# A change to a kernel

A Trainium2 kernel in Tile for eight cores. Each change is traced through the code before it is run; then its result is given, and at the end why.

## The inputs

From the reference program:

~~~python
kernel_name = 'mk_seq_preln_d1_jaxref_r4_a450f1'
~~~

The reference program's inputs, by name, type and shape, before any split over the cores:

~~~text
L0_attn_x: bfloat16 [8, 1024, 256]
L0_attn_ln1_w: bfloat16 [256]
L0_attn_ln1_b: bfloat16 [256]
L0_attn_q_w: bfloat16 [256, 256]
L0_attn_q_b: bfloat16 [256]
L0_attn_k_w: bfloat16 [256, 256]
L0_attn_k_b: bfloat16 [256]
L0_attn_v_w: bfloat16 [256, 256]
L0_attn_v_b: bfloat16 [256]
L0_attn_o_w: bfloat16 [256, 256]
L0_attn_o_b: bfloat16 [256]
L0_attn_ln2_w: bfloat16 [256]
L0_attn_ln2_b: bfloat16 [256]
L0_attn_fc_w: bfloat16 [1024, 256]
L0_attn_fc_b: bfloat16 [1024]
L0_attn_proj_w: bfloat16 [256, 1024]
L0_attn_proj_b: bfloat16 [256]
L0_ffn_W1: bfloat16 [256, 1024]
L0_ffn_b1: bfloat16 [1024]
L0_ffn_W2: bfloat16 [1024, 256]
L0_ffn_b2: bfloat16 [256]
~~~

## The kernel

This version passes the check below.

~~~python
import concourse.libnrt as L
from concourse import mybir
from concourse.masks import make_block_diagonal, make_identity
ACT = mybir.ActivationFunctionType
ALU = mybir.AluOpType
BF = mybir.dt.bfloat16
F32 = mybir.dt.float32
EPS = 1e-5
NG = 4
def input_shard_spec():
    return {"L0_attn_x": (("core_a", "core_b", "hbm"), None, None)}
def kernel(tc, ins, outs):
    nc = tc.nc
    V, S, PL, PE, SY = nc.vector, nc.scalar, nc.gpsimd, nc.tensor, nc.sync
    x, out = ins["L0_attn_x"], outs[0]
    g = {k[3:]: v for k, v in ins.items()}
    outv = out[:, :, :].rearrange("r (p t) c -> p r t c", p=128)
    xv = x[0, :, :].rearrange("(p t) c -> p t c", p=128)
    from contextlib import ExitStack
    with ExitStack() as es:
        cp = es.enter_context(tc.sbuf_pool(name="const", bufs=1))
        wk = es.enter_context(tc.sbuf_pool(name="work", bufs=1))
        ps = es.enter_context(tc.psum_pool(name="psum", bufs=1))
        def psT(shape):
            return ps.tile(shape, BF, name="psT", tag="T", bufs=2)
        def psM(shape):
            return ps.tile(shape, F32, name="psM", tag="mm", bufs=4)
        def psA(shape):
            return ps.tile(shape, F32, name="psA", tag="acc", bufs=2)
        xg = [cp.tile([128, 2, 256], BF, name=f"x{i}") for i in range(NG)]
        for i in range(NG):
            SY.dma_start(out=xg[i][:], in_=xv[:, 2 * i : 2 * i + 2, :])
        raw = {}
        def load_w(eng, name, key, a):
            t = cp.tile([128, a, g[key].shape[1]], BF, name=f"raw_{name}")
            eng.dma_start(out=t[:], in_=g[key][:, :].rearrange("(a p) c -> p a c", p=128))
            raw[name] = t
        load_w(S, "k", "attn_k_w", 2)
        load_w(S, "q", "attn_q_w", 2)
        load_w(S, "v", "attn_v_w", 2)
        load_w(S, "o", "attn_o_w", 2)
        rows = cp.tile([28, 128], BF, name="rows")
        r0 = 0
        for key in ("attn_ln1_w", "attn_ln1_b", "attn_q_b", "attn_v_b", "attn_ln2_w", "attn_ln2_b", "attn_fc_b", "ffn_b1"):
            n = g[key].shape[0] // 128
            PL.dma_start(out=rows[r0 : r0 + n, :], in_=g[key][:].rearrange("(a c) -> a c", c=128))
            r0 += n
        kb2 = cp.tile([2, 256], BF, name="kb2")
        V.memset(kb2[:], 1.0)
        S.dma_start(out=kb2[0:1, :], in_=g["attn_k_b"][:].rearrange("(a c) -> a c", a=1))
        vb1 = cp.tile([1, 256], BF, name="vb1")
        S.dma_start(out=vb1[:], in_=g["attn_v_b"][:].rearrange("(a c) -> a c", a=1))
        qbr = cp.tile([1, 256], BF, name="qbr")
        S.dma_start(out=qbr[:], in_=g["attn_q_b"][:].rearrange("(a c) -> a c", a=1))
        qb2 = cp.tile([2, 256], BF, name="qb2")
        V.memset(qb2[:], 1.0)
        V.tensor_copy(out=qb2[0:1, :].rearrange("p (d h) -> p d h", d=16), in_=qbr[:].rearrange("p (h d) -> p d h", d=16))
        bro = {}
        for key in ("attn_o_b", "attn_proj_b", "ffn_b2"):
            t = cp.tile([128, 256], BF, name=f"b_{key}")
            SY.dma_start(out=t[:], in_=g[key][:].partition_broadcast(128))
            bro[key] = t
        load_w(SY, "fc", "attn_fc_w", 8)
        load_w(SY, "p", "attn_proj_w", 2)
        load_w(SY, "w1", "ffn_W1", 2)
        load_w(SY, "w2", "ffn_W2", 8)
        ident = cp.tile([128, 128], BF, name="ident")
        make_identity(nc, ident[:])
        Kbd = [cp.tile([128, 32, 128], BF, name=f"Kbd{j}") for j in range(2)]
        Qbd = [cp.tile([128, 32, 128], BF, name=f"Qbd{j}") for j in range(2)]
        Va = [cp.tile([128, 32, 17], BF, name=f"Va{j}") for j in range(2)]
        for j in range(2):
            (V if j else PL).memset(Kbd[j][:].bitcast(F32), 0.0)
            (V if j else PL).memset(Qbd[j][:].bitcast(F32), 0.0)
            V.memset(Va[j][:, :, 16:17], 1.0)
        ones = cp.tile([128, 128], BF, name="ones")
        V.memset(ones[:], 1.0)
        nh = cp.tile([128, 2], F32, name="nh")
        V.memset(nh[:], -0.5)
        cbias = cp.tile([128, 2], F32, name="cbias")
        V.memset(cbias[:, 0:1], EPS * EPS / (1.0 + EPS))
        V.memset(cbias[:, 1:2], -1.0)
        cols = cp.tile([128, 28], F32, name="cols")
        pc = psT([128, 28])
        PE.transpose(pc[:], rows[:], ident[0:28, 0:28])
        V.tensor_copy(out=cols[:], in_=pc[:])
        w1s = cp.tile([128, 2], F32, name="w1s")
        V.tensor_scalar(w1s[:], cols[:, 0:2], (1.0 + EPS) ** -0.5, None, ALU.mult)
        w2c, b2c = cols[:, 8:10], cols[:, 10:12]
        fcb, ffb = cols[:, 12:20], cols[:, 20:28]
        wT = {}
        def trans_small(name, eng):
            p = psT([128, 2, 256])
            for cc in range(2):
                for oc in range(2):
                    PE.transpose(p[:, cc, oc * 128 : oc * 128 + 128], raw[name][:, oc, cc * 128 : cc * 128 + 128], ident[:])
            t = cp.tile([128, 2, 256], BF, name=f"wT_{name}")
            if name == "q":
                for cc in range(2):
                    V.tensor_copy(out=t[:, cc, :].rearrange("p (d h) -> p h d", d=16), in_=p[:, cc, :].rearrange("p (h d) -> p h d", d=16))
            elif eng is S:
                S.activation(t[:], p[:], ACT.Copy)
            else:
                V.tensor_copy(out=t[:], in_=p[:])
            wT[name] = t
        zg = [None] * NG
        mv1 = [None] * NG
        y0b = [None] * NG
        xpb = [None] * NG
        xnT = [wk.tile([128, 2, 512], BF, name=f"xnT{h}") for h in range(2)]
        scr = {n: [nc.dram_tensor(f"scr_{n}{i}", [256, 256], BF) for i in range(NG)] for n in "kqva"}
        def row(t):
            return t[:, :].rearrange("(p a) c -> p a c", a=2)
        def stats(src, tag):
            mv = wk.tile([128, 2, 2], F32, name=f"mv{tag}")
            for t in range(2):
                st = wk.tile([128, 6], F32, name="st", tag="st", bufs=4)
                V.bn_stats(out=st[:], in_=src[:, t, :])
                V.bn_aggr(out=mv[:, t, :], in_=st[:])
            return mv
        def rstd_pool(mv, tag):
            ve = wk.tile([128, 2], F32, name=f"ve{tag}")
            PL.tensor_scalar(ve[:], mv[:, :, 1], EPS, None, ALU.add)
            r = wk.tile([128, 2], F32, name=f"r{tag}")
            PL.tensor_tensor(r[:], ve[:], nh[:], ALU.pow)
            return r
        def norm(eng, dst, src, mv, r):
            for t in range(2):
                eng.tensor_scalar(dst[:, t, :], src[:, t, :], mv[:, t, 0:1], r[:, t : t + 1], ALU.subtract, ALU.mult)
        def trans_z(z):
            p = psT([128, 2, 256])
            for cc in range(2):
                for t in range(2):
                    PE.transpose(p[:, cc, t * 128 : t * 128 + 128], z[:, t, cc * 128 : cc * 128 + 128], ident[:])
            return p
        def phase_a(i):
            mv = stats(xg[i], f"a{i}")
            mv1[i] = mv
            lv = wk.tile([128, 2], F32, name=f"lv{i}")
            S.activation(lv[:], mv[:, :, 1], ACT.Ln, bias=cbias[:, 0:1])
            r1 = wk.tile([128, 2], F32, name=f"r1{i}")
            S.activation(r1[:], lv[:], ACT.Exp, scale=-0.5)
            z = wk.tile([128, 2, 256], BF, name=f"z{i}")
            norm(V, z, xg[i], mv, r1)
            zg[i] = z
            p = trans_z(z)
            h, o = i // 2, (i % 2) * 256
            S.activation(xnT[h][:, 0, o : o + 256], p[:, 0, :], ACT.Identity, bias=cols[:, 2:3], scale=w1s[:, 0:1])
            V.tensor_scalar(xnT[h][:, 1, o : o + 256], p[:, 1, :], w1s[:, 1:2], cols[:, 3:4], ALU.mult, ALU.add)
            sl = i % 2
            def proj3(name, brow):
                pp = psM([128, 2, 256])
                for t in range(2):
                    PE.matmul(pp[:, t, :], ones[0 : brow.shape[0], :], brow[:], start=True, stop=False)
                    for cc in range(2):
                        PE.matmul(pp[:, t, :], xnT[h][:, cc, o + t * 128 : o + t * 128 + 128], wT[name][:, cc, :], start=False, stop=cc == 1)
                return pp
            for name, brow in (("k", kb2), ("q", qb2), ("v", vb1)):
                pp = proj3(name, brow)
                r = wk.tile([128, 2, 256], BF, name=f"tm_{name}", tag=f"tm_{name}", bufs=2)
                if name != "v":
                    ek = wk.tile([128, 2, 256], BF, name="ek", tag="ek", bufs=2)
                    S.activation(ek[:], pp[:], ACT.Exp, bias=cbias[:, 1:2])
                    V.scalar_tensor_tensor(r[:], ek[:], 1.0, pp[:], ALU.min, ALU.max)
                else:
                    S.activation(r[:], pp[:], ACT.Copy)
                SY.dma_start(out=row(scr[name][i]), in_=r[:])
                if name == "v":
                    SY.dma_start(out=Va[sl][:, :, 0:16], in_=scr["v"][i][:, :].rearrange("(k u) (h e) -> (u h) k e", u=8, h=16))
                else:
                    dst = Kbd if name == "k" else Qbd
                    src = scr[name][i][:, :].rearrange("(k u) (h d) -> u h k d", u=8, h=16)
                    for u in range(8):
                        SY.dma_start(out=dst[sl][u * 16 : u * 16 + 16, :, u * 16 : u * 16 + 16], in_=src[u])
        at = [None] * NG
        def attn(i):
            sl = i % 2
            ao = wk.tile([128, 32, 16], BF, name="ao", tag="ao", bufs=2)
            for hf in range(2):
                kvp = psM([128, 16, 17])
                for k in range(16):
                    PE.matmul(kvp[:, k, :], Kbd[sl][:, hf * 16 + k, :], Va[sl][:, hf * 16 + k, :], start=True, stop=True)
                kvs = wk.tile([128, 16, 17], BF, name="kvs", tag="kvs", bufs=2)
                S.activation(kvs[:], kvp[:], ACT.Copy)
                op = psM([128, 16, 17])
                for k in range(16):
                    PE.matmul(op[:, k, :], Qbd[sl][:, hf * 16 + k, :], kvs[:, k, :], start=True, stop=True)
                rd = wk.tile([128, 16, 1], F32, name="rd", tag="rd", bufs=2)
                V.reciprocal(rd[:], op[:, :, 16:17])
                V.tensor_tensor(ao[:, hf * 16 : hf * 16 + 16, :], op[:, :, 0:16], rd[:].broadcast_to([128, 16, 16]), ALU.mult)
            SY.dma_start(out=scr["a"][i][:, :].rearrange("(k u) (h e) -> (u h) k e", u=8, h=16), in_=ao[:])
            t = wk.tile([128, 2, 256], BF, name=f"at{i}")
            SY.dma_start(out=t[:], in_=row(scr["a"][i]))
            at[i] = t
        trans_small("k", V)
        trans_small("q", V)
        trans_small("v", S)
        phase_a(0)
        phase_a(1)
        trans_small("o", S)
        def bc(t):
            return t[:].rearrange("p (a c) -> p a c", a=1).broadcast_to([128, 2, 256])
        def prep(i):
            r0_ = rstd_pool(mv1[i], f"y{i}")
            y = wk.tile([128, 2, 256], BF, name="yy", tag="yy", bufs=2)
            norm(PL, y, xg[i], mv1[i], r0_)
            yb = wk.tile([128, 2, 256], BF, name=f"y0b{i}")
            PL.tensor_tensor(yb[:], y[:], bc(bro["attn_o_b"]), ALU.add)
            y0b[i] = yb
            xp = wk.tile([128, 2, 256], BF, name=f"xpb{i}")
            PL.tensor_tensor(xp[:], xg[i][:], bc(bro["attn_proj_b"]), ALU.add)
            xpb[i] = xp
        prep(0)
        prep(1)
        fcT = cp.tile([128, 2, 1024], BF, name="fcT")
        for cc in range(2):
            p = psT([128, 8, 128])
            for hc in range(8):
                PE.transpose(p[:, hc, :], raw["fc"][:, hc, cc * 128 : cc * 128 + 128], ident[:])
            V.tensor_copy(out=fcT[:, cc, :], in_=p[:].rearrange("p a b -> p (a b)"))
        pT = cp.tile([128, 8, 256], BF, name="pT")
        for hh in range(2):
            p = psT([128, 4, 256])
            for hc in range(4):
                for cc in range(2):
                    PE.transpose(p[:, hc, cc * 128 : cc * 128 + 128], raw["p"][:, cc, (hh * 4 + hc) * 128 : (hh * 4 + hc) * 128 + 128], ident[:])
            S.activation(pT[:, hh * 4 : hh * 4 + 4, :], p[:], ACT.Copy)
        x1 = [None] * NG
        xx = [None] * NG
        z2T = [None] * NG
        hT = [None] * NG
        x3 = [None] * NG
        x3b = [None] * NG
        z3T = [None] * NG
        fT = [None] * NG
        def o_stage(i):
            h, o = i // 2, (i % 2) * 256
            p = trans_z(at[i])
            aT = wk.tile([128, 2, 256], BF, name="aT", tag="aT", bufs=2)
            V.tensor_copy(out=aT[:], in_=p[:])
            op = psA([128, 2, 256])
            for t in range(2):
                for j in range(2):
                    PE.matmul(op[:, t, :], aT[:, j, t * 128 : t * 128 + 128], wT["o"][:, j, :], start=j == 0, stop=j == 1)
            a = wk.tile([128, 2, 256], BF, name=f"x1{i}")
            V.tensor_tensor(a[:], op[:], y0b[i][:], ALU.add)
            x1[i] = a
            mv = stats(a, f"b{i}")
            r = rstd_pool(mv, f"b{i}")
            z = wk.tile([128, 2, 256], BF, name="zb", tag="zb", bufs=2)
            norm(V, z, a, mv, r)
            s = wk.tile([128, 2, 256], BF, name=f"xx{i}")
            PL.tensor_tensor(s[:], a[:], xpb[i][:], ALU.add)
            xx[i] = s
            p = trans_z(z)
            t_ = wk.tile([128, 2, 256], BF, name=f"z2T{i}")
            S.activation(t_[:, 0, :], p[:, 0, :], ACT.Identity, bias=b2c[:, 0:1], scale=w2c[:, 0:1])
            V.tensor_scalar(t_[:, 1, :], p[:, 1, :], w2c[:, 1:2], b2c[:, 1:2], ALU.mult, ALU.add)
            z2T[i] = t_
        def up(wt, zt, bias, func, tag, i):
            hdst = wk.tile([128, 8, 256], BF, name=f"{tag}{i}")
            for hp in range(4):
                p = psM([128, 2, 256])
                for u in range(2):
                    hc = hp * 2 + u
                    for cc in range(2):
                        PE.matmul(p[:, u, :], wt[:, cc, hc * 128 : hc * 128 + 128], zt[:, cc, :], start=cc == 0, stop=cc == 1)
                for u in range(2):
                    hc = hp * 2 + u
                    S.activation(hdst[:, hc, :], p[:, u, :], func, bias=bias[:, hc : hc + 1])
            return hdst
        def down(wt, ht):
            p = psA([128, 2, 256])
            for t in range(2):
                for hc in range(8):
                    PE.matmul(p[:, t, :], ht[:, hc, t * 128 : t * 128 + 128], wt[:, hc, :], start=hc == 0, stop=hc == 7)
            return p
        def fc(i):
            hT[i] = up(fcT, z2T[i], fcb, ACT.Gelu, "hT", i)
        def proj(i):
            p = down(pT, hT[i])
            a = wk.tile([128, 2, 256], BF, name=f"x3{i}")
            V.tensor_tensor(a[:], p[:], xx[i][:], ALU.add)
            mv = stats(a, f"c{i}")
            r = rstd_pool(mv, f"c{i}")
            z = wk.tile([128, 2, 256], BF, name="zc", tag="zc", bufs=2)
            norm(V, z, a, mv, r)
            s = wk.tile([128, 2, 256], BF, name=f"x3b{i}")
            PL.tensor_tensor(s[:], a[:], bc(bro["ffn_b2"]), ALU.add)
            x3b[i] = s
            p = trans_z(z)
            t_ = wk.tile([128, 2, 256], BF, name=f"z3T{i}")
            V.tensor_copy(out=t_[:], in_=p[:])
            z3T[i] = t_
        def ffn1(i):
            fT[i] = up(raw["w1"], z3T[i], ffb, ACT.Relu, "fT", i)
        ot = [wk.tile([128, 2, 256], BF, name=f"ot{i}") for i in range(NG)]
        def ffn2(i):
            p = down(raw["w2"], fT[i])
            V.tensor_tensor(ot[i][:], p[:], x3b[i][:], ALU.add)
        attn(0)
        phase_a(2)
        prep(2)
        attn(1)
        phase_a(3)
        prep(3)
        o_stage(0)
        attn(2)
        o_stage(1)
        attn(3)
        o_stage(2)
        o_stage(3)
        for i in range(NG):
            fc(i)
        for i in range(NG):
            proj(i)
        for i in range(NG):
            ffn1(i)
        for i in range(NG):
            ffn2(i)
        every = [cp.tile([128, 8, 2, 256], BF, name=f"every{i}") for i in range(NG)]
        with tc.collective(replica_groups=[list(range(8))], shared_outs=[e[:] for e in every], sems=NG) as cc:
            for arm in tc.SwitchCoreId([mybir.EngineType.Pool, mybir.EngineType.SP], n=128):
                rank = arm.logical % 8
                root = arm.logical - rank
                def phys(r):
                    return L.PhysicalAddress.from_phys(L.logical_to_physical_core_id(root + r, arm.node_id_4), node_id=arm.node_id_4)
                rp = phys(0)
                if rank == 0:
                    cc.wait_entry_barrier(synchronizes=[])
                    nm = sum(bin(L.get_dma_mask_from_physical(phys(r).phys, rp.phys)).count("1") for r in range(1, 8))
                    for i in range(NG):
                        SY.dma_start(out=outv[:, 0, 2 * i : 2 * i + 2, :], in_=ot[i][:])
                        cc.wait_inc(cc.sems[i], nm, acquire=[every[i][:]])
                        SY.dma_start(out=outv[:, 1:8, 2 * i : 2 * i + 2, :], in_=every[i][:, 1:8, :, :])
                else:
                    m = L.get_dma_mask_from_physical(arm.pa.phys, rp.phys)
                    for i in range(NG):
                        cc.remote_dma(every[i][:, rank, :, :], ot[i][:], remote_sem=cc.sems[i], pid=rp.pnc, routing_id=rp.rid, dma_engine_mask=m)
~~~

## The check

Each version is built for the chip and then run in the instruction-level simulator with its race detector on. The run must end, and the outputs must be finite and agree with the reference within bounds. A version can fail by a data race, a semaphore race, a deadlock, NaN or inf, wrong values, a read of memory that it has not written, or a refusal by the build. The simulator fills memory that was never written with NaN and refuses most reads of bytes that still belong to an earlier tile. Tile gives a tile its slot at its first write; tiles of one tag take their slots in the order in which the code first writes them, while other ready work may be reordered; a deadlock over slots is found when the kernel is built.

## Change 1, to the kernel above

~~~diff
--- before.py
+++ after.py
@@ -36,18 +36,26 @@
             eng.dma_start(out=t[:], in_=g[key][:, :].rearrange("(a p) c -> p a c", p=128))
             raw[name] = t
         load_w(S, "k", "attn_k_w", 2)
+        load_w(S, "v", "attn_v_w", 2)
         load_w(S, "q", "attn_q_w", 2)
-        load_w(S, "v", "attn_v_w", 2)
-        load_w(S, "o", "attn_o_w", 2)
-        rows = cp.tile([28, 128], BF, name="rows")
-        r0 = 0
-        for key in ("attn_ln1_w", "attn_ln1_b", "attn_q_b", "attn_v_b", "attn_ln2_w", "attn_ln2_b", "attn_fc_b", "ffn_b1"):
-            n = g[key].shape[0] // 128
-            PL.dma_start(out=rows[r0 : r0 + n, :], in_=g[key][:].rearrange("(a c) -> a c", c=128))
-            r0 += n
-        kb2 = cp.tile([2, 256], BF, name="kb2")
-        V.memset(kb2[:], 1.0)
-        S.dma_start(out=kb2[0:1, :], in_=g["attn_k_b"][:].rearrange("(a c) -> a c", a=1))
+        rows = {}
+        def load_rows(eng, name, keys):
+            n = sum(g[k].shape[0] // 128 for k in keys)
+            t = cp.tile([n, 128], BF, name=f"rows_{name}")
+            r0 = 0
+            for key in keys:
+                m = g[key].shape[0] // 128
+                eng.dma_start(out=t[r0 : r0 + m, :], in_=g[key][:].rearrange("(a c) -> a c", c=128))
+                r0 += m
+            rows[name] = t
+        load_rows(PL, "a", ("attn_ln1_w", "attn_ln1_b"))
+        def brow(name, key):
+            t = cp.tile([2, 256], BF, name=name)
+            V.memset(t[:], 1.0)
+            src = g[key][:].rearrange("(a c) -> a c", a=1)
+            return t, src
+        kb2, src = brow("kb2", "attn_k_b")
+        S.dma_start(out=kb2[0:1, :], in_=src)
         vb1 = cp.tile([1, 256], BF, name="vb1")
         S.dma_start(out=vb1[:], in_=g["attn_v_b"][:].rearrange("(a c) -> a c", a=1))
         qbr = cp.tile([1, 256], BF, name="qbr")
@@ -55,13 +63,15 @@
         qb2 = cp.tile([2, 256], BF, name="qb2")
         V.memset(qb2[:], 1.0)
         V.tensor_copy(out=qb2[0:1, :].rearrange("p (d h) -> p d h", d=16), in_=qbr[:].rearrange("p (h d) -> p d h", d=16))
+        load_w(SY, "o", "attn_o_w", 2)
+        load_w(SY, "fc", "attn_fc_w", 8)
+        load_w(SY, "p", "attn_proj_w", 2)
         bro = {}
         for key in ("attn_o_b", "attn_proj_b", "ffn_b2"):
             t = cp.tile([128, 256], BF, name=f"b_{key}")
             SY.dma_start(out=t[:], in_=g[key][:].partition_broadcast(128))
             bro[key] = t
-        load_w(SY, "fc", "attn_fc_w", 8)
-        load_w(SY, "p", "attn_proj_w", 2)
+        load_rows(SY, "b", ("attn_ln2_w", "attn_ln2_b", "attn_fc_b", "ffn_b1"))
         load_w(SY, "w1", "ffn_W1", 2)
         load_w(SY, "w2", "ffn_W2", 8)
         ident = cp.tile([128, 128], BF, name="ident")
@@ -69,25 +79,24 @@
         Kbd = [cp.tile([128, 32, 128], BF, name=f"Kbd{j}") for j in range(2)]
         Qbd = [cp.tile([128, 32, 128], BF, name=f"Qbd{j}") for j in range(2)]
         Va = [cp.tile([128, 32, 17], BF, name=f"Va{j}") for j in range(2)]
+        V.memset(Kbd[0][:].bitcast(F32), 0.0)
+        PL.memset(Qbd[0][:].bitcast(F32), 0.0)
         for j in range(2):
-            (V if j else PL).memset(Kbd[j][:].bitcast(F32), 0.0)
-            (V if j else PL).memset(Qbd[j][:].bitcast(F32), 0.0)
             V.memset(Va[j][:, :, 16:17], 1.0)
         ones = cp.tile([128, 128], BF, name="ones")
         V.memset(ones[:], 1.0)
-        nh = cp.tile([128, 2], F32, name="nh")
-        V.memset(nh[:], -0.5)
-        cbias = cp.tile([128, 2], F32, name="cbias")
-        V.memset(cbias[:, 0:1], EPS * EPS / (1.0 + EPS))
-        V.memset(cbias[:, 1:2], -1.0)
-        cols = cp.tile([128, 28], F32, name="cols")
-        pc = psT([128, 28])
-        PE.transpose(pc[:], rows[:], ident[0:28, 0:28])
-        V.tensor_copy(out=cols[:], in_=pc[:])
+        cbias = cp.tile([128, 1], F32, name="cbias")
+        V.memset(cbias[:], -1.0)
+        def columns(name):
+            n = rows[name].shape[0]
+            t = cp.tile([128, n], F32, name=f"cols_{name}")
+            p = psT([128, n])
+            PE.transpose(p[:], rows[name][:], ident[0:n, 0:n])
+            V.tensor_copy(out=t[:], in_=p[:])
+            return t
+        ca = columns("a")
         w1s = cp.tile([128, 2], F32, name="w1s")
-        V.tensor_scalar(w1s[:], cols[:, 0:2], (1.0 + EPS) ** -0.5, None, ALU.mult)
-        w2c, b2c = cols[:, 8:10], cols[:, 10:12]
-        fcb, ffb = cols[:, 12:20], cols[:, 20:28]
+        V.tensor_scalar(w1s[:], ca[:, 0:2], (1.0 + EPS) ** -0.5, None, ALU.mult)
         wT = {}
         def trans_small(name, eng):
             p = psT([128, 2, 256])
@@ -118,11 +127,9 @@
                 V.bn_stats(out=st[:], in_=src[:, t, :])
                 V.bn_aggr(out=mv[:, t, :], in_=st[:])
             return mv
-        def rstd_pool(mv, tag):
-            ve = wk.tile([128, 2], F32, name=f"ve{tag}")
-            PL.tensor_scalar(ve[:], mv[:, :, 1], EPS, None, ALU.add)
+        def rstd_pool(mv, tag, eps=EPS):
             r = wk.tile([128, 2], F32, name=f"r{tag}")
-            PL.tensor_tensor(r[:], ve[:], nh[:], ALU.pow)
+            PL.tensor_scalar(r[:], mv[:, :, 1], eps, -0.5, ALU.add, ALU.pow)
             return r
         def norm(eng, dst, src, mv, r):
             for t in range(2):
@@ -136,17 +143,14 @@
         def phase_a(i):
             mv = stats(xg[i], f"a{i}")
             mv1[i] = mv
-            lv = wk.tile([128, 2], F32, name=f"lv{i}")
-            S.activation(lv[:], mv[:, :, 1], ACT.Ln, bias=cbias[:, 0:1])
-            r1 = wk.tile([128, 2], F32, name=f"r1{i}")
-            S.activation(r1[:], lv[:], ACT.Exp, scale=-0.5)
+            r1 = rstd_pool(mv, f"a{i}", EPS * EPS / (1.0 + EPS))
             z = wk.tile([128, 2, 256], BF, name=f"z{i}")
             norm(V, z, xg[i], mv, r1)
             zg[i] = z
             p = trans_z(z)
             h, o = i // 2, (i % 2) * 256
-            S.activation(xnT[h][:, 0, o : o + 256], p[:, 0, :], ACT.Identity, bias=cols[:, 2:3], scale=w1s[:, 0:1])
-            V.tensor_scalar(xnT[h][:, 1, o : o + 256], p[:, 1, :], w1s[:, 1:2], cols[:, 3:4], ALU.mult, ALU.add)
+            S.activation(xnT[h][:, 0, o : o + 256], p[:, 0, :], ACT.Identity, bias=ca[:, 2:3], scale=w1s[:, 0:1])
+            V.tensor_scalar(xnT[h][:, 1, o : o + 256], p[:, 1, :], w1s[:, 1:2], ca[:, 3:4], ALU.mult, ALU.add)
             sl = i % 2
             def proj3(name, brow):
                 pp = psM([128, 2, 256])
@@ -155,16 +159,16 @@
                     for cc in range(2):
                         PE.matmul(pp[:, t, :], xnT[h][:, cc, o + t * 128 : o + t * 128 + 128], wT[name][:, cc, :], start=False, stop=cc == 1)
                 return pp
-            for name, brow in (("k", kb2), ("q", qb2), ("v", vb1)):
+            for name, brow in (("k", kb2), ("v", vb1), ("q", qb2)):
                 pp = proj3(name, brow)
-                r = wk.tile([128, 2, 256], BF, name=f"tm_{name}", tag=f"tm_{name}", bufs=2)
+                r = wk.tile([128, 2, 256], BF, name=f"tm_{name}", tag=f"tm_{name}", bufs=4)
                 if name != "v":
                     ek = wk.tile([128, 2, 256], BF, name="ek", tag="ek", bufs=2)
-                    S.activation(ek[:], pp[:], ACT.Exp, bias=cbias[:, 1:2])
+                    S.activation(ek[:], pp[:], ACT.Exp, bias=cbias[:, 0:1])
                     V.scalar_tensor_tensor(r[:], ek[:], 1.0, pp[:], ALU.min, ALU.max)
                 else:
                     S.activation(r[:], pp[:], ACT.Copy)
-                SY.dma_start(out=row(scr[name][i]), in_=r[:])
+                PL.dma_start(out=row(scr[name][i]), in_=r[:])
                 if name == "v":
                     SY.dma_start(out=Va[sl][:, :, 0:16], in_=scr["v"][i][:, :].rearrange("(k u) (h e) -> (u h) k e", u=8, h=16))
                 else:
@@ -188,16 +192,10 @@
                 rd = wk.tile([128, 16, 1], F32, name="rd", tag="rd", bufs=2)
                 V.reciprocal(rd[:], op[:, :, 16:17])
                 V.tensor_tensor(ao[:, hf * 16 : hf * 16 + 16, :], op[:, :, 0:16], rd[:].broadcast_to([128, 16, 16]), ALU.mult)
-            SY.dma_start(out=scr["a"][i][:, :].rearrange("(k u) (h e) -> (u h) k e", u=8, h=16), in_=ao[:])
+            PL.dma_start(out=scr["a"][i][:, :].rearrange("(k u) (h e) -> (u h) k e", u=8, h=16), in_=ao[:])
             t = wk.tile([128, 2, 256], BF, name=f"at{i}")
-            SY.dma_start(out=t[:], in_=row(scr["a"][i]))
+            PL.dma_start(out=t[:], in_=row(scr["a"][i]))
             at[i] = t
-        trans_small("k", V)
-        trans_small("q", V)
-        trans_small("v", S)
-        phase_a(0)
-        phase_a(1)
-        trans_small("o", S)
         def bc(t):
             return t[:].rearrange("p (a c) -> p a c", a=1).broadcast_to([128, 2, 256])
         def prep(i):
@@ -210,8 +208,20 @@
             xp = wk.tile([128, 2, 256], BF, name=f"xpb{i}")
             PL.tensor_tensor(xp[:], xg[i][:], bc(bro["attn_proj_b"]), ALU.add)
             xpb[i] = xp
+        trans_small("k", V)
+        trans_small("v", S)
+        trans_small("q", V)
+        phase_a(0)
+        PL.memset(Kbd[1][:].bitcast(F32), 0.0)
+        PL.memset(Qbd[1][:].bitcast(F32), 0.0)
+        phase_a(1)
+        phase_a(2)
+        phase_a(3)
+        attn(0)
+        trans_small("o", V)
         prep(0)
-        prep(1)
+        cb = columns("b")
+        w2c, b2c, fcb, ffb = cb[:, 0:2], cb[:, 2:4], cb[:, 4:12], cb[:, 12:20]
         fcT = cp.tile([128, 2, 1024], BF, name="fcT")
         for cc in range(2):
             p = psT([128, 8, 128])
@@ -298,26 +308,32 @@
         def ffn2(i):
             p = down(raw["w2"], fT[i])
             V.tensor_tensor(ot[i][:], p[:], x3b[i][:], ALU.add)
-        attn(0)
-        phase_a(2)
+        o_stage(0)
+        attn(1)
+        prep(1)
+        o_stage(1)
+        attn(2)
         prep(2)
-        attn(1)
-        phase_a(3)
+        o_stage(2)
+        attn(3)
         prep(3)
-        o_stage(0)
-        attn(2)
-        o_stage(1)
-        attn(3)
-        o_stage(2)
         o_stage(3)
-        for i in range(NG):
-            fc(i)
-        for i in range(NG):
-            proj(i)
-        for i in range(NG):
-            ffn1(i)
-        for i in range(NG):
-            ffn2(i)
+        fc(0)
+        fc(1)
+        proj(0)
+        fc(2)
+        proj(1)
+        ffn1(0)
+        fc(3)
+        proj(2)
+        ffn1(1)
+        ffn2(0)
+        proj(3)
+        ffn1(2)
+        ffn2(1)
+        ffn1(3)
+        ffn2(2)
+        ffn2(3)
         every = [cp.tile([128, 8, 2, 256], BF, name=f"every{i}") for i in range(NG)]
         with tc.collective(replica_groups=[list(range(8))], shared_outs=[e[:] for e in every], sems=NG) as cc:
             for arm in tc.SwitchCoreId([mybir.EngineType.Pool, mybir.EngineType.SP], n=128):
~~~

### Trace

1. The diff, in order.
 - Weight loads: the `q` and `v` loads swap, and `o` moves to the SY queue. `rows` [28,128] becomes `rows_a` [4,128] on PL and `rows_b` [20,128] on SY. The helper `brow` builds `kb2`. `fc` and `p` load before the `bro` broadcasts.
 - Memsets: `Kbd[0]` on V and `Qbd[0]` on PL. `Kbd[1]` and `Qbd[1]` move to PL, after `phase_a(0)`.
 - `nh` is gone, `cbias` is [128,1], and `cols` becomes `ca` and later `cb`.
 - `rstd_pool` becomes one PL `tensor_scalar` with add and pow. `phase_a` uses it in place of Ln and Exp.
 - Projection order becomes k, v, q. The `tm_*` tags go from `bufs=2` to `bufs=4`. The `scr` stores and `at` loads move to PL.
 - Order: all four `phase_a` calls come before `attn(0)`. `trans_small("o")`, `prep`, `o_stage` and the FFN stages are interleaved differently.

2. Row and column indices. `rows_a` holds ln1_w in rows 0-1 and ln1_b in rows 2-3. The readers are `ca[:, 0:2]`, `ca[:, 2:3]` and `ca[:, 3:4]`, which match. `rows_b` holds ln2_w 0-1, ln2_b 2-3, fc_b 4-11 and ffn_b1 12-19. The slices `cb[:, 0:2], cb[:, 2:4], cb[:, 4:12], cb[:, 12:20]` match. The dropped `attn_q_b` and `attn_v_b` columns had no reader. `w2c` and `b2c` are assigned before the first `o_stage` call, so the closures find them.

3. `kb2`. `V.memset(t[:], 1.0)` writes both rows, then the S DMA overwrites row 0. Row 1 stays 1.0, as before. The helper name `brow` is shadowed only inside `phase_a` and `proj3`, after its last use. Closed.

4. `rstd_pool`. `PL.tensor_scalar(r[:], mv[:, :, 1], eps, -0.5, ALU.add, ALU.pow)` reads SBUF and writes SBUF F32, so GpSimd touches no PSUM. It gives (var + eps)^-0.5. For `phase_a` eps is `EPS * EPS / (1.0 + EPS)`, the constant the Ln bias held. The tag names `a{i}`, `y{i}`, `b{i}`, `c{i}` do not repeat. The remaining `cbias` reader uses column 0, which holds -1.0. Closed.

5. Block-diagonal zeros. `Kbd[1]` and `Qbd[1]` are zeroed before `phase_a(1)` writes their diagonal blocks. Nothing zeroes them afterwards. All of each tile is therefore written before `attn(1)` reads it. Closed.

6. Does the buffering of K, Q and V still fit the order? `phase_a` ends with `dst[sl][u * 16 : u * 16 + 16, :, ...]` for `sl = i % 2`, and `attn` reads `Kbd[sl]`, `Qbd[sl]` and `Va[sl]`. There are two of each.
 - `phase_a(0)` fills slot 0 and `phase_a(1)` fills slot 1.
 - `phase_a(2)` overwrites the diagonal blocks of slot 0 and `phase_a(3)` those of slot 1.
 - Only then is `attn(0)` traced. It reads slot 0, which holds group 2.
 - `attn(1)` reads slot 1, which holds group 3. `attn(2)` and `attn(3)` happen to read the right groups.
 Dependencies follow the written order, so there is no race. The attention of groups 0 and 1 is simply that of groups 2 and 3. In the earlier version `attn(0)` stood before `phase_a(2)`. This is a certain value fault if the kernel builds.

7. Does the larger `tm` buffering fit SBUF? Each `tm` tile is 1024 bytes per partition. Three tags with two more slots each add 6144 bytes, so the total is formed, padding small tiles to 32 bytes.
 - Constants: `xg` 4096; raw k, q, v, o 4096; raw fc, p, w1, w2 16384; two `rows` 512; `kb2`, `vb1`, `qbr`, `qb2` 2048; `bro` 1536; `ident` 256. Running sum 28928.
 - `Kbd` and `Qbd` 4 x 8192 = 32768; `Va` 2176; `ones` 256; `cbias`, `ca`, `cb`, `w1s` 32+32+96+32 = 192. Running sum 64320.
 - `wT` 4096; `fcT` 4096; `pT` 4096; `every` 4 x 8192 = 32768. Constants total 109376.
 - Work: `xnT` 4096; `mv` 12 x 32 = 384; `st` 128; `r` 16 x 32 = 512. Sum 5120.
 - Eleven families of four 1024-byte tiles (`z`, `y0b`, `xpb`, `at`, `x1`, `xx`, `z2T`, `x3`, `x3b`, `z3T`, `ot`) 45056. Sum 50176.
 - `tm` 3 x 4 x 1024 = 12288; `ek`, `ao`, `yy`, `aT`, `zb`, `zc` 2048 each = 12288; `kvs` 1088; `rd` 128. Sum 75968.
 - `hT` and `fT` 16384 each. Work total 108736.
 The whole is 218112 bytes.

8. The limit. The Trainium skill's SBUF page gives 224 KiB active per partition on trn2, less a 16 KiB descriptor scratch, about 208 KiB, which is 212992 bytes. The sum exceeds that by 5120 bytes.
 As a check, the earlier version had `tm` 6144 lower and one `rows` tile fewer (256). `nh` added 32. `cols`, `cbias` and `w1s` together took 192, as the new four do. `r`, `ve`, `lv` and `r1` took 1024 against 512. That gives 218112 - 6144 - 256 + 32 + 512 = 212256, which is a little under the limit. The passing version agrees with the limit and the new one crosses it. Both pools stay open to the end of the kernel, and every name is a tag of its own, so no slot is shared across these families.

9. PSUM and slot order. Tags T, mm and acc hold 2 + 4 + 2 = 8 banks, unchanged. A `psT` tile of [128,20] or [128,4] still takes one bank. `psA` in the interleaved tail is consumed by a V add straight after each `down`. Each `o_stage(i)` follows `attn(i)` and `prep(i)`, and each `fc`, `proj`, `ffn1`, `ffn2` follows its producer. No cycle is found.

10. DMA moves. The `scr` store on PL and its read-back on SY are ordered only by a wait. The Trainium skill's DMA page says two DMAs are not ordered by their queue. Tile emits the waits from the traced accesses of the DRAM tensors, and each `scr` tensor is still written before it is read. All sources and destinations are SBUF or DRAM and of one dtype. Closed.

11. Weighing. Two faults stand. Group mixing in `Kbd`, `Qbd` and `Va` gives finite wrong values, certain on any schedule that runs. The space total crosses the 208 KiB limit by 5 KiB, and that is met at the build, before anything runs. The limit is stated as approximate, so wrong values remain the second likeliest result. The forecast is a refusal for lack of SBUF space, caused by `bufs=4` on the `tm_*` tags.

Verdict before the run: the build refuses it (chance of passing: 3 in 100).

### Result

The version was refused by the build.

~~~text
AssertionError: tensor_scalar on nc.gpsimd: op0=add and op1=pow must each be one of bypass, add, subtract, mult, max, min, is_equal, is_gt, is_ge, is_le, is_lt, the Pool engine's TENSOR_SCALAR op set (neuron-cc: NCC_IXCG966 "Instruction engine check failed (Pool)"; a bit-vector op pair is a Vector-engine-only form there, NCC_IBIR766). not_equal and the bit-vector ops run on nc.vector.tensor_scalar; divide, pow, mod and abs_max on neither engine's tensor_scalar
~~~

## Trying a fix

The message refuses `PL.tensor_scalar(r[:], mv[:, :, 1], eps, -0.5, ALU.add, ALU.pow)`: op1=pow is outside Pool's TENSOR_SCALAR set, and V's form refuses it too. The change fused an add and a `tensor_tensor` pow into that line; step 4 checked memory and arithmetic, not the op set. It is the only tensor_scalar with pow. A repair must supply the power otherwise; restoring `nh` and the Pool `tensor_tensor` keeps Ln and Exp away, with `eps` still passed. Two hidden faults must go too. Step 6: `attn(0)` and `attn(1)` need to precede the `phase_a` calls that refill their slots; four slot pairs would not fit. Steps 7 and 8: 218112 bytes exceed the limit of about 208 KiB, so `tm_*` returns to two buffers, saving 6144.

~~~diff
--- before.py
+++ after.py
@@ -86,4 +86,6 @@
         ones = cp.tile([128, 128], BF, name="ones")
         V.memset(ones[:], 1.0)
+        nh = cp.tile([128, 2], F32, name="nh")
+        V.memset(nh[:], -0.5)
         cbias = cp.tile([128, 1], F32, name="cbias")
         V.memset(cbias[:], -1.0)
@@ -129,6 +131,8 @@
             return mv
         def rstd_pool(mv, tag, eps=EPS):
+            ve = wk.tile([128, 2], F32, name="ve", tag="ve", bufs=2)
+            PL.tensor_scalar(ve[:], mv[:, :, 1], eps, None, ALU.add)
             r = wk.tile([128, 2], F32, name=f"r{tag}")
-            PL.tensor_scalar(r[:], mv[:, :, 1], eps, -0.5, ALU.add, ALU.pow)
+            PL.tensor_tensor(r[:], ve[:], nh[:], ALU.pow)
             return r
         def norm(eng, dst, src, mv, r):
@@ -162,5 +166,5 @@
             for name, brow in (("k", kb2), ("v", vb1), ("q", qb2)):
                 pp = proj3(name, brow)
-                r = wk.tile([128, 2, 256], BF, name=f"tm_{name}", tag=f"tm_{name}", bufs=4)
+                r = wk.tile([128, 2, 256], BF, name=f"tm_{name}", tag=f"tm_{name}", bufs=2)
                 if name != "v":
                     ek = wk.tile([128, 2, 256], BF, name="ek", tag="ek", bufs=2)
@@ -216,7 +220,8 @@
         PL.memset(Qbd[1][:].bitcast(F32), 0.0)
         phase_a(1)
+        attn(0)
         phase_a(2)
+        attn(1)
         phase_a(3)
-        attn(0)
         trans_small("o", V)
         prep(0)
@@ -310,5 +315,4 @@
             V.tensor_tensor(ot[i][:], p[:], x3b[i][:], ALU.add)
         o_stage(0)
-        attn(1)
         prep(1)
         o_stage(1)
~~~

The Pool add and `tensor_tensor` pow are forms that the passing kernel already built. Each attention now reads its slot before the refill. The space total becomes 218112 - 6144 + 32 for `nh` + 64 for the shared `ve` = 212064 bytes, below the 212256 of the passing version. PSUM tags stay at eight banks. The remaining risks are the short-run DMA stores now issued from Pool and an unforeseen slot cycle; both look small. Chance of passing: 85 in 100.

The patched version passed the check.

The pass confirms that the Pool add and `tensor_tensor` pow build, and that this order gives right values; the patched version was not run on a chip. For the check, the patch cures the refusal. "Two hidden faults must go too" is unproven for space, since no run tested `bufs=4` alone. Given up are the fused instruction, the two extra `tm_*` buffers and `phase_a(2)` and `phase_a(3)` before `attn(0)`; the add could also stand on V.

## Why change 1 failed

The rule comes from the message: an ALU op must be one that the instruction form accepts on its engine. Operand shapes and memories play no part in this refusal. The earlier kernel was protected because its Pool `tensor_scalar` in `rstd_pool` only added `EPS`, and a Pool `tensor_tensor` took the power from `nh`.

A second rule, which played no part in the refusal, is that in written order a group's data in `Kbd[sl]`, `Qbd[sl]` and `Va[sl]` has to be read before a later group overwrites it; the earlier kernel had `attn(0)` before `phase_a(2)` and `attn(1)` before `phase_a(3)`.

On a chip. The build refuses this version, so no program exists and nothing reaches a chip.

The trace in hindsight. The forecast of a refusal was right. Its cause was wrong, however: step 11 predicted "a refusal for lack of SBUF space", while the message refuses `pow`.

Step 4 says "It gives (var + eps)^-0.5" and is marked closed, but the instruction is refused. It tested memory and value there, not whether `pow` is legal in a Pool `tensor_scalar`.

The sums of steps 7 and 8 recount to 218112 and 212256 bytes. Whether the builder would also refuse the former was not run.

Step 6's fault, groups 2 and 3 overwriting groups 0 and 1 before `attn(0)`, follows from the code. The patched version removes it and passes, but no run showed its wrong values.

To carry over. When a change fuses two Pool instructions into one `tensor_scalar`, check each ALU op against the set that this instruction form accepts on that engine; that `tensor_tensor` takes `pow` there does not show that `tensor_scalar` does.
